# A change to a kernel

A Trainium2 kernel in raw Bass. Each change is traced through the code before it is run; then its result is given, and at the end why.

## The inputs

From the reference program:

~~~python
kernel_name = 'mk_dlrm_tower_d1_rec_r8_48d76f'
~~~

The reference program's inputs, by name, type and shape:

~~~text
dense_ctx: float32 [1024, 16]
ids: int32 [1024, 40]
tbl_0: float32 [1250, 64]
tbl_1: float32 [1250, 64]
tbl_2: float32 [1250, 64]
tbl_3: float32 [1000, 64]
tbl_4: float32 [125000, 64]
tbl_5: float32 [125000, 64]
tbl_6: float32 [1250, 64]
tbl_7: float32 [125000, 64]
tbl_8: float32 [1250, 64]
tbl_9: float32 [12500, 64]
tbl_10: float32 [12500, 64]
tbl_11: float32 [1250, 64]
tbl_12: float32 [12500, 64]
tbl_13: float32 [1000, 64]
tbl_14: float32 [12500, 64]
tbl_15: float32 [12500, 64]
tbl_16: float32 [12500, 64]
tbl_17: float32 [1000, 64]
tbl_18: float32 [12500, 64]
tbl_19: float32 [1000, 64]
tbl_20: float32 [1250, 64]
tbl_21: float32 [1000, 64]
tbl_22: float32 [1250, 64]
tbl_23: float32 [1250, 64]
tbl_24: float32 [1250, 64]
tbl_25: float32 [1250, 64]
tbl_26: float32 [1250, 64]
tbl_27: float32 [1000, 64]
tbl_28: float32 [1250, 64]
tbl_29: float32 [1250, 64]
tbl_30: float32 [1000, 64]
tbl_31: float32 [1250, 64]
tbl_32: float32 [1250, 64]
tbl_33: float32 [1250, 64]
tbl_34: float32 [1000, 64]
tbl_35: float32 [1250, 64]
tbl_36: float32 [1250, 64]
tbl_37: float32 [1000, 64]
tbl_38: float32 [1000, 64]
tbl_39: float32 [1000, 64]
W_top1: float32 [796, 512]
b_top1: float32 [512]
W_top2: float32 [512, 256]
b_top2: float32 [256]
W_top3: float32 [256, 1]
L0_rec_kernel: float32 [64, 780, 64]
~~~

## The kernel

This version passes the check below.

~~~python
from contextlib import ExitStack
import numpy as np
import concourse.bass as bass
from concourse import mybir
P = 128
FIELDS, EMBED, BATCH = 40, 64, 1024
DENSE, HID1, HID2 = 16, 512, 256
BLOCKS = FIELDS // 2
HALF = 512
HALVES = BATCH // HALF
BTILES = BATCH // P
QUAD = 4
GROUP = 16 * QUAD
CHUNK = 4
STEP_COLS = 2 * P
TABLE_ROWS = [1250, 1250, 1250, 1000, 125000, 125000, 1250, 125000, 1250, 12500, 12500, 1250, 12500, 1000,
              12500, 12500, 12500, 1000, 12500, 1000, 1250, 1000, 1250, 1250, 1250, 1250, 1250, 1000, 1250,
              1250, 1000, 1250, 1250, 1250, 1000, 1250, 1250, 1000, 1000, 1000]
HOT_BLOCKS = 2
HOT_FIELDS = 2 * HOT_BLOCKS
HOT_TILES = -(-min(TABLE_ROWS) // P)
SMALL = [f for f in range(FIELDS) if TABLE_ROWS[f] <= HOT_TILES * P][:HOT_FIELDS]
ORDER = SMALL + [f for f in range(FIELDS) if f not in SMALL]
RAW_RING, X_RING, Y_RING = 4, 2, 8
R_RING, HL_RING = 2, 2
def pair_index(i, j):
    return i * (2 * FIELDS - i - 1) // 2 + (j - i - 1)
def plan():
    steps, tiles = [], []
    for n in range(BLOCKS):
        if n % 2:
            steps.append(("diag", n, n, len(tiles)))
            tiles.append([(2 * n - 2, 2 * n - 1), (2 * n, 2 * n + 1)])
        for m in range(n):
            steps.append(("full", n, m, len(tiles)))
            tiles.append([(2 * m, 2 * n), (2 * m + 1, 2 * n)])
            tiles.append([(2 * m, 2 * n + 1), (2 * m + 1, 2 * n + 1)])
    return steps, tiles
STEPS, TILES = plan()
NSTEPS, NTILES = len(STEPS), len(TILES)
CHUNKS = NSTEPS // CHUNK
QUADS = -(-NTILES // QUAD)
GROUPS = -(-NTILES // GROUP)
DENSE_ROW = P - DENSE
SEL = 32 - 2
assert NSTEPS % CHUNK == 0
def z_row(q):
    return q // GROUP, 32 * (q % QUAD) + 2 * ((q % GROUP) // QUAD)
def sum_place(i):
    return QUAD * (i // HALVES) + QUAD + 1 + 2 * (i % HALVES)
AHEAD = 4
LOW = 4
MID = 6
def turn_steps():
    first = [next((s for s, x in enumerate(STEPS) if x[1] == n), 0) for n in range(BLOCKS)]
    out = [0, 0]
    for n in range(2, BLOCKS):
        ahead = 0 if n <= LOW else 2 if n < MID else AHEAD
        out.append(first[n] - ahead)
    return out
TURN = turn_steps()
LO_LATER = 2
LOW_AT = [min(TURN[n] + LO_LATER, next((s for s, q in enumerate(STEPS) if q[1] == n), 0)) for n in range(BLOCKS)]
X_POOL = 8
K_POOL = 10
CALM = 36
PER_STEP = 2
def gather_plan():
    out = [[] for _ in range(NSTEPS)]
    units = [(n, t, f) for n in range(HOT_BLOCKS + RAW_RING, BLOCKS) for t in range(BTILES) for f in range(2)]
    for s in range(NSTEPS):
        while units and TURN[units[0][0] - RAW_RING] <= s and (s < CALM or len(out[s]) < PER_STEP):
            out[s].append(units.pop(0))
    assert not units
    for s, us in enumerate(out):
        assert all(s < TURN[n] or s < CALM for n, _, _ in us)
    return out
GATHERS = gather_plan()
def build(nc, dense_t, ids, hot_ids, hot_tables, tables, w1, b1, w2, b2, w3, kstream, consts, out):
    F32, F32R, I32 = mybir.dt.float32, mybir.dt.float32r, mybir.dt.int32
    ALU, ACT = mybir.AluOpType, mybir.ActivationFunctionType
    with ExitStack() as ctx:
        def sb(name, shape, dt=F32):
            return ctx.enter_context(nc.sbuf_tensor(name, shape, dt))
        def sem(name):
            return ctx.enter_context(nc.semaphore(name))
        cst = sb("cst", [P, P + SEL + 32 + HOT_TILES])
        ident = cst[:, 0:P]
        sel = cst[:, P:P + SEL + 32]
        hot_row = cst[:, P + SEL + 32:]
        idx = sb("idx", [P, BTILES, FIELDS], I32)
        raw = sb("raw", [P, RAW_RING, BTILES, P])
        emb = sb("emb", [P, BLOCKS, BATCH])
        diag_emb = sb("diag_emb", [P, BATCH])
        x = sb("x", [P, X_RING, 2, BATCH], F32R)
        low = sb("low", [P, BATCH], F32R)
        k_raw = sb("k_raw", [P, R_RING, CHUNK, STEP_COLS])
        k_hi = sb("k_hi", [P, HL_RING, CHUNK, STEP_COLS], F32R)
        k_lo = sb("k_lo", [P, HL_RING, CHUNK, STEP_COLS], F32R)
        y = sb("y", [P, Y_RING, BATCH])
        with ExitStack() as early:
            def hot(name, shape, dt=F32):
                return early.enter_context(nc.sbuf_tensor(name, shape, dt))
            hot_raw = hot("hot_raw", [P, 2, HOT_TILES, EMBED])
            hot_idx = hot("hot_idx", [P, 2, BATCH], I32)
            hot_w = hot("hot_w", [P, 2, HOT_TILES, 2 * EMBED], F32R)
            onehot = hot("onehot", [P, 2, BATCH], F32R)
        z = sb("z", [P, GROUPS, BATCH])
        w3_sb = sb("w3_sb", [P, HID2 // P])
        b1_sb = sb("b1_sb", [P, HID1 // P])
        b2_sb = sb("b2_sb", [P, HID2 // P])
        out_sb = y[0:1, 0, :]
        w1_sb = raw[:, :, :, :].rearrange("p r t c -> p (r t c)")[:, 0:GROUPS * HID1].rearrange(
            "p (g n) -> p g n", g=GROUPS)
        w2_sb = emb[:, BLOCKS - 1, :].rearrange("p (k n) -> p k n", n=HID2)
        h1 = emb[:, 0:HID1 // P, :]
        h2 = emb[:, HID1 // P:HID1 // P + HID2 // P, :]
        prod = [ctx.enter_context(nc.psum_tensor(f"prod{i}", [P, BATCH], F32)) for i in range(2)]
        zsum = ctx.enter_context(nc.psum_tensor("zsum", [P, BATCH], F32))
        turned = ctx.enter_context(nc.psum_tensor("turned", [P, BATCH], F32))
        idx_in = sem("idx_in")
        const_in = sem("const_in")
        small_in = sem("small_in")
        w1_in = sem("w1_in")
        w2_in = sem("w2_in")
        gathered = [sem(f"gathered{i}") for i in range(RAW_RING)]
        hot_in = [sem(f"hot_in{i}") for i in range(2)]
        hot_hi = sem("hot_hi")
        hot_lo = sem("hot_lo")
        onehot_ready = sem("onehot_ready")
        onehot_used = sem("onehot_used")
        looked = [turned, prod[0], prod[1]]
        hot_low_saved = sem("hot_low_saved")
        hot_summed = sem("hot_summed")
        k_in = [sem(f"k_in{i}") for i in range(R_RING)]
        khi_ready = sem("khi_ready")
        klo_ready = sem("klo_ready")
        block_turned = sem("block_turned")
        emb_ready = sem("emb_ready")
        block_saved = sem("block_saved")
        xhi_ready = sem("xhi_ready")
        high_ready = sem("high_ready")
        low_ready = sem("low_ready")
        xlo_ready = sem("xlo_ready")
        prod_ready = sem("prod_ready")
        y_ready = sem("y_ready")
        half_summed = sem("half_summed")
        z_saved = sem("z_saved")
        h_acc = sem("h_acc")
        h_ready = sem("h_ready")
        out_done = sem("out_done")
        def steps_tiles(s):
            return STEPS[s][3] if s < NSTEPS else NTILES
        def tiles_before_block(n):
            return next((STEPS[s][3] for s in range(NSTEPS) if STEPS[s][1] >= n), NTILES)
        block = ctx.enter_context(nc.Block())
        @block.sync
        def _(sp):
            sp.dma_start(idx[:, :, :], ids.rearrange("(t p) f -> p t f", p=P)).then_inc(idx_in, 16)
            def load_hot(f):
                if f >= 2:
                    sp.wait_ge(onehot_ready, HOT_TILES * (f - 1))
                sp.dma_start(hot_raw[:, f % 2, :, :], hot_tables[f]).then_inc(hot_in[f % 2], 16)
                sp.dma_start(hot_idx[:, f % 2, :], hot_ids[f, :].partition_broadcast(P)).then_inc(hot_in[f % 2], 16)
            load_hot(0)
            sp.dma_start(cst[:, :], consts).then_inc(const_in, 16)
            load_hot(1)
            for c in range(CHUNKS):
                if c == R_RING:
                    for f in range(2, HOT_FIELDS):
                        load_hot(f)
                if c >= R_RING:
                    sp.wait_ge(klo_ready, c - R_RING + 1)
                for h in range(2):
                    sp.dma_start(k_raw[64 * h:64 * h + 64, c % R_RING, :, :],
                                 kstream[:, c, :, :]).then_inc(k_in[c % R_RING], 16)
                if c == 2:
                    sp.dma_start(w3_sb[:, :], w3).then_inc(small_in, 16)
                    sp.dma_start(b1_sb[:, :], b1).then_inc(small_in, 16)
                    sp.dma_start(b2_sb[:, :], b2).then_inc(small_in, 16)
            sp.wait_ge(block_turned, BLOCKS - HOT_BLOCKS)
            sp.dma_start(w1_sb, w1).then_inc(w1_in, 16)
            sp.dma_start(z[DENSE_ROW:P, GROUPS - 1, :], dense_t).then_inc(small_in, 16)
            sp.wait_ge(xlo_ready, 2 * (BLOCKS - HOT_BLOCKS))
            sp.dma_start(w2_sb, w2).then_inc(w2_in, 16)
            sp.wait_ge(h_ready, 2 * (HID1 // P + HID2 // P) + HALVES)
            sp.dma_start(out, out_sb).then_inc(out_done, 16)
            sp.wait_ge(out_done, 16)
        def split_weights(eng, c):
            eng.wait_ge(khi_ready, c + 1)
            eng.tensor_tensor(k_lo[:, c % HL_RING, :, :], k_raw[:, c % R_RING, :, :],
                              k_hi[:, c % HL_RING, :, :].bitcast(F32), ALU.subtract).then_inc(klo_ready, 1)
        def split_block(eng, n):
            eng.wait_ge(emb_ready, n + 1 - HOT_BLOCKS)
            eng.wait_ge(high_ready, n + 1 - HOT_BLOCKS)
            eng.tensor_tensor(low[:, :], emb[:, n, :], low[:, :].bitcast(F32), ALU.subtract).then_inc(low_ready, 1)
        @block.gpsimd
        def _(pool):
            def gather(n, t, f):
                field = ORDER[2 * n + f]
                pool.indirect_dma_start(
                    raw[:, (n - HOT_BLOCKS) % RAW_RING, t, EMBED * f:EMBED * (f + 1)], None, tables[field],
                    bass.IndirectOffsetOnAxis(ap=idx[:, t, field:field + 1], axis=0),
                ).then_inc(gathered[(n - HOT_BLOCKS) % RAW_RING], 16)
            pool.wait_ge(idx_in, 16)
            for n in range(HOT_BLOCKS, HOT_BLOCKS + RAW_RING):
                for t in range(BTILES):
                    for f in range(2):
                        gather(n, t, f)
            for s in range(NSTEPS):
                c = s // CHUNK + 1
                if s % CHUNK == 2 and max(2, K_POOL) <= c < CHUNKS:
                    split_weights(pool, c)
                for nn in range(X_POOL, BLOCKS):
                    if TURN[nn] == s:
                        split_block(pool, nn)
                for n, t, f in GATHERS[s]:
                    if (t, f) == (0, 0):
                        pool.wait_ge(block_turned, n + 1 - HOT_BLOCKS - RAW_RING)
                    gather(n, t, f)
        @block.tensor
        def _(pe):
            pe.wait_ge(const_in, 16)
            def turn(n):
                slot, turn_no = (n - HOT_BLOCKS) % RAW_RING, (n - HOT_BLOCKS) // RAW_RING
                pe.wait_ge(gathered[slot], 16 * 2 * BTILES * (turn_no + 1))
                if n:
                    pe.wait_ge(block_saved, n)
                for t in range(BTILES):
                    last = pe.transpose(turned[:, P * t:P * (t + 1)], raw[:, slot, t, :], ident)
                last.then_inc(block_turned, 1)
            def look_up(n):
                for i in range(2 * n, 2 * n + 2):
                    if i >= len(looked):
                        pe.wait_ge(hot_summed, i + 1 - len(looked))
                    pe.wait_ge(hot_lo, i + 1)
                    for t in range(HOT_TILES):
                        pe.wait_ge(onehot_ready, HOT_TILES * i + t + 1)
                        for h in range(HALVES):
                            cols = slice(HALF * h, HALF * (h + 1))
                            last = pe.matmul(looked[i % 3][:, cols], hot_w[:, i % 2, t, :], onehot[:, t % 2, cols],
                                             start=(t == 0), stop=(t == HOT_TILES - 1))
                        last.then_inc(onehot_used, 1)
            def product(q, passes):
                if q >= 2:
                    pe.wait_ge(y_ready, q - 1)
                acc = prod[q % 2]
                for i, (w, mov) in enumerate(passes):
                    for h in range(HALVES):
                        last = pe.matmul(acc[:, HALF * h:HALF * (h + 1)], w, mov[:, HALF * h:HALF * (h + 1)],
                                         start=(i == 0), stop=(i == len(passes) - 1))
                last.then_inc(prod_ready, 1)
            def reduce_quad(k, h):
                tiles = range(QUAD * k, min(QUAD * (k + 1), NTILES))
                g, slot = QUAD * k // GROUP, (QUAD * k % GROUP) // QUAD
                if slot == 0 and g:
                    pe.wait_ge(z_saved, HALVES * (g - 1) + h + 1)
                pe.wait_ge(y_ready, tiles[-1] + 1)
                for q in tiles:
                    c = 32 * (q % QUAD)
                    last = pe.matmul(zsum[c:c + 32, HALF * h:HALF * (h + 1)],
                                     sel[:, SEL - 2 * slot:SEL - 2 * slot + 32],
                                     y[:, q % Y_RING, HALF * h:HALF * (h + 1)],
                                     start=(slot == 0), stop=(q + QUAD >= min(NTILES, GROUP * (g + 1))),
                                     tile_position=(0, c))
                last.then_inc(half_summed, 1)
            def reduce_due(q, sums):
                while sum_place(sums) == q:
                    reduce_quad(sums // HALVES, sums % HALVES)
                    sums += 1
                return sums
            look_up(0)
            look_up(1)
            pe.wait_ge(hot_summed, HOT_FIELDS - 1)
            sums = 0
            for s, (kind, n, m, q) in enumerate(STEPS):
                for nn in range(2, BLOCKS):
                    if TURN[nn] == s:
                        turn(nn)
                c = s // CHUNK
                if s % CHUNK == 0:
                    pe.wait_ge(klo_ready, c + 1)
                if s == 0 or STEPS[s - 1][1] != n:
                    if n < HOT_BLOCKS:
                        pe.wait_ge(xhi_ready, 2 * (n + 1))
                    else:
                        pe.wait_ge(xlo_ready, 2 * (n - HOT_BLOCKS + 1))
                hi, lo = (k[:, c % HL_RING, s % CHUNK, :] for k in (k_hi, k_lo))
                if kind == "full":
                    for f in range(2):
                        cols = slice(P * f, P * (f + 1))
                        mov = x[:, n % X_RING, f, :]
                        product(q + f, [(hi[:, cols], mov), (lo[:, cols], mov)])
                        sums = reduce_due(q + f, sums)
                else:
                    passes = []
                    for f in range(2):
                        cols = slice(P * f, P * (f + 1))
                        mov = x[:, (n - 1 + f) % X_RING, 1, :]
                        passes += [(hi[:, cols], mov), (lo[:, cols], mov)]
                    product(q, passes)
                    sums = reduce_due(q, sums)
            while sums < HALVES * QUADS:
                reduce_quad(sums // HALVES, sums % HALVES)
                sums += 1
            pe.wait_ge(small_in, 16 * 4)
            pe.wait_ge(w1_in, 16)
            pe.wait_ge(w2_in, 16)
            banks = [prod[0][:, 0:HALF], prod[0][:, HALF:], prod[1][:, 0:HALF], prod[1][:, HALF:]]
            accs = 0
            def layer(w, src, rows, h, k_tiles, out_rows, need):
                nonlocal accs
                pe.wait_ge(*need)
                if accs >= 4:
                    pe.wait_ge(h_ready, accs - 3)
                for k in range(k_tiles):
                    last = pe.matmul(banks[accs % 4][0:out_rows, :], w[:, k, rows],
                                     src[:, k, HALF * h:HALF * (h + 1)], start=(k == 0), stop=(k == k_tiles - 1))
                last.then_inc(h_acc, 1)
                accs += 1
            for h in range(HALVES):
                for m in range(HID1 // P):
                    layer(w1_sb, z, slice(P * m, P * (m + 1)), h, GROUPS, P, (z_saved, HALVES * (GROUPS - 1) + h + 1))
            for h in range(HALVES):
                for m in range(HID2 // P):
                    layer(w2_sb, h1, slice(P * m, P * (m + 1)), h, HID1 // P, P, (h_ready, HID1 // P * (h + 1)))
            w3_v = w3_sb[:, :].rearrange("p (k o) -> p k o", o=1)
            for h in range(HALVES):
                layer(w3_v, h2, slice(0, 1), h, HID2 // P, 1, (h_ready, 2 * HID1 // P + HID2 // P * (h + 1)))
        @block.scalar
        def _(act):
            def split_k(c):
                act.wait_ge(k_in[c % R_RING], 32 * (c // R_RING + 1))
                if c >= HL_RING:
                    act.wait_ge(prod_ready, steps_tiles(CHUNK * (c - HL_RING + 1)))
                act.copy(k_hi[:, c % HL_RING, :, :], k_raw[:, c % R_RING, :, :]).then_inc(khi_ready, 1)
            def save_block(n):
                act.wait_ge(block_turned, n + 1 - HOT_BLOCKS)
                if n >= X_RING:
                    act.wait_ge(prod_ready, tiles_before_block(n - 1) + (n % 2 == 0))
                act.copy(low[:, :], turned[:, :]).then_inc(high_ready, 1)
                act.copy(emb[:, n, :], turned[:, :]).then_inc(emb_ready, 1)
                for f in range(2):
                    rows = slice(64 * f, 64 * f + 64)
                    act.copy(x[rows, n % X_RING, f, :], turned[rows, :]).then_inc(xhi_ready, 1)
                r = slice(64 * (n % 2), 64 * (n % 2) + 64)
                if n >= 2 and n % 2 == 0:
                    act.wait_ge(y_ready, tiles_before_block(n - 1) + 1)
                act.copy(diag_emb[r, :], turned[0:64, :]).then_inc(block_saved, 1)
            def save_low(n):
                act.wait_ge(low_ready, n + 1 - HOT_BLOCKS)
                for f in range(2):
                    act.copy(x[64 - 64 * f:128 - 64 * f, n % X_RING, f, :],
                             low[64 * f:64 * f + 64, :].bitcast(F32)).then_inc(xlo_ready, 1)
            def last_sum(i):
                return HALVES * (min(GROUP // QUAD * (i // HALVES + 1), QUADS) - 1) + i % HALVES
            def save_z(i):
                g, h = i // HALVES, slice(HALF * (i % HALVES), HALF * (i % HALVES + 1))
                act.wait_ge(half_summed, last_sum(i) + 1)
                rows = P if g < GROUPS - 1 else DENSE_ROW
                act.copy(z[0:rows, g, h], zsum[0:rows, h]).then_inc(z_saved, 1)
            def split_hot(f):
                act.wait_ge(hot_in[f % 2], 32 * (f // 2 + 1))
                if f >= 2:
                    act.wait_ge(onehot_used, HOT_TILES * (f - 1))
                act.copy(hot_w[:, f % 2, :, 0:EMBED], hot_raw[:, f % 2, :, :]).then_inc(hot_hi, 1)
            def save_hot(n):
                for f in range(2):
                    i = 2 * n + f
                    rows = slice(64 * f, 64 * f + 64)
                    if 1 < i + 1 < HOT_FIELDS:
                        split_hot(i + 1)
                    act.wait_ge(onehot_used, HOT_TILES * (i + 1))
                    act.copy(x[:, n % X_RING, f, :], looked[i % 3][:, :]).then_inc(xhi_ready, 1)
                    act.copy(emb[rows, n, :], looked[i % 3][64:128, :]).then_inc(hot_low_saved, 1)
                act.wait_ge(hot_summed, 2 * n + 1)
                act.copy(diag_emb[64 * (n % 2):64 * (n % 2) + 64, :], emb[0:64, n, :]).then_inc(block_saved, 1)
            split_hot(0)
            split_hot(1)
            save_hot(0)
            split_k(0)
            save_hot(1)
            split_k(1)
            groups = 0
            for s in range(NSTEPS):
                if s % CHUNK == 2 and s // CHUNK + 1 >= 2 and s // CHUNK + 1 < CHUNKS:
                    split_k(s // CHUNK + 1)
                for nn in range(2, BLOCKS):
                    if TURN[nn] == s:
                        save_block(nn)
                    if LOW_AT[nn] == s:
                        save_low(nn)
                while groups < HALVES * GROUPS and sum_place(last_sum(groups)) < steps_tiles(s + 1):
                    save_z(groups)
                    groups += 1
            while groups < HALVES * GROUPS:
                save_z(groups)
                groups += 1
            banks = [prod[0][:, 0:HALF], prod[0][:, HALF:], prod[1][:, 0:HALF], prod[1][:, HALF:]]
            accs = 0
            for dst, bias, mtiles in ((h1, b1_sb, HID1 // P), (h2, b2_sb, HID2 // P)):
                for h in range(HALVES):
                    for m in range(mtiles):
                        act.wait_ge(h_acc, accs + 1)
                        act.activation(dst[:, m, HALF * h:HALF * (h + 1)], banks[accs % 4], ACT.Relu,
                                       bias=bias[:, m:m + 1]).then_inc(h_ready, 1)
                        accs += 1
            for h in range(HALVES):
                act.wait_ge(h_acc, accs + 1)
                act.copy(out_sb[:, HALF * h:HALF * (h + 1)], banks[accs % 4][0:1, :]).then_inc(h_ready, 1)
                accs += 1
        @block.vector
        def _(dve):
            def multiply(q, e):
                dve.wait_ge(prod_ready, q + 1)
                if q >= Y_RING:
                    dve.wait_ge(half_summed, HALVES * ((q - Y_RING) // QUAD + 1))
                dve.tensor_tensor(y[:, q % Y_RING, :], prod[q % 2][:, :], e, ALU.mult).then_inc(y_ready, 1)
            def add_hot(i):
                rows = slice(64 * (i % 2), 64 * (i % 2) + 64)
                dve.wait_ge(hot_low_saved, i + 1)
                dve.tensor_tensor(emb[rows, i // 2, :], looked[i % 3][0:64, :], emb[rows, i // 2, :],
                                  ALU.add).then_inc(hot_summed, 1)
            dve.wait_ge(const_in, 16)
            for i in range(HOT_FIELDS):
                dve.wait_ge(hot_hi, i + 1)
                dve.tensor_tensor(hot_w[:, i % 2, :, EMBED:], hot_raw[:, i % 2, :, :],
                                  hot_w[:, i % 2, :, 0:EMBED].bitcast(F32), ALU.subtract).then_inc(hot_lo, 1)
                for t in range(HOT_TILES):
                    if i and t == 5:
                        add_hot(i - 1)
                    if HOT_TILES * i + t >= 2:
                        dve.wait_ge(onehot_used, HOT_TILES * i + t - 1)
                    dve.tensor_scalar(onehot[:, t % 2, :], hot_idx[:, i % 2, :], hot_row[:, t:t + 1], None,
                                      ALU.is_equal).then_inc(onehot_ready, 1)
            add_hot(HOT_FIELDS - 1)
            split_weights(dve, 0)
            split_weights(dve, 1)
            for s, (kind, n, m, q) in enumerate(STEPS):
                c = s // CHUNK + 1
                if s % CHUNK == 2 and 2 <= c < min(K_POOL, CHUNKS):
                    split_weights(dve, c)
                for nn in range(HOT_BLOCKS, X_POOL):
                    if TURN[nn] == s:
                        split_block(dve, nn)
                if kind == "full":
                    if m < HOT_BLOCKS:
                        dve.wait_ge(hot_summed, 2 * m + 2)
                    else:
                        dve.wait_ge(emb_ready, m + 1 - HOT_BLOCKS)
                    for f in range(2):
                        multiply(q + f, emb[:, m, :])
                else:
                    dve.wait_ge(block_saved, n + 1)
                    multiply(q, diag_emb[:, :])
def kernel(**inputs):
    import concourse.bacc as bacc
    from concourse.bass_utils import run_bass_kernel_spmd
    a = {k: np.asarray(v) for k, v in inputs.items()}
    K = a["L0_rec_kernel"]
    kstream = np.zeros((EMBED, NSTEPS, 2, 2, EMBED), K.dtype)
    def weights(i, j):
        a, b = ORDER[i], ORDER[j]
        return K[:, pair_index(a, b)] if a < b else K[:, pair_index(b, a)].T
    for s, (kind, n, m, q) in enumerate(STEPS):
        if kind == "full":
            for f in range(2):
                for r in range(2):
                    kstream[:, s, f, r] = weights(*TILES[q + f][r])
        else:
            for f in range(2):
                kstream[:, s, f, f] = weights(*TILES[q][f])
    kstream = kstream.reshape(EMBED, CHUNKS, CHUNK, STEP_COLS)
    W1 = a["W_top1"]
    w1 = np.zeros((P, GROUPS, HID1), W1.dtype)
    for q, pairs in enumerate(TILES):
        g, row = z_row(q)
        for r in range(2):
            w1[row + r, g] = W1[pair_index(*sorted(ORDER[i] for i in pairs[r]))]
    w1[DENSE_ROW:, GROUPS - 1] = W1[-DENSE:]
    consts = np.zeros((P, P + SEL + 32 + HOT_TILES), np.float32)
    consts[:, P + SEL + 32:] = np.arange(P * HOT_TILES).reshape(P, HOT_TILES)
    hot_tables = np.zeros((HOT_FIELDS, P * HOT_TILES, EMBED), K.dtype)
    for i, f in enumerate(SMALL):
        hot_tables[i, 0:TABLE_ROWS[f]] = a[f"tbl_{f}"]
    consts[:, 0:P] = np.eye(P, dtype=np.float32)
    for r in range(2):
        consts[64 * r:64 * r + 64, P + SEL + r] = 1.0
    def chunks(w, n):
        return np.ascontiguousarray(w.reshape(n, P, -1).transpose(1, 0, 2))
    arrays = {
        "dense_t": np.ascontiguousarray(a["dense_ctx"].T),
        "ids": a["ids"],
        "hot_ids": np.ascontiguousarray(a["ids"].T[SMALL]),
        "hot_tables": hot_tables.reshape(HOT_FIELDS, P, HOT_TILES, EMBED),
        "w1": w1,
        "b1": np.ascontiguousarray(a["b_top1"].reshape(-1, P).T),
        "w2": chunks(a["W_top2"], HID1 // P),
        "b2": np.ascontiguousarray(a["b_top2"].reshape(-1, P).T),
        "w3": np.ascontiguousarray(a["W_top3"].reshape(-1, P).T),
        "kstream": kstream,
        "consts": consts,
    }
    for f in ORDER[HOT_FIELDS:]:
        arrays[f"tbl_{f}"] = a[f"tbl_{f}"]
    nc = bacc.Bacc("TRN2", target_bir_lowering=False, num_devices=1)
    h = {k: nc.dram_tensor(k, v.shape, mybir.dt.from_np(v.dtype), kind="ExternalInput").ap()
         for k, v in arrays.items()}
    out = nc.dram_tensor("out", (BATCH, 1), mybir.dt.float32, kind="ExternalOutput").ap()
    build(nc, h["dense_t"], h["ids"], h["hot_ids"], h["hot_tables"],
          {f: h[f"tbl_{f}"] for f in ORDER[HOT_FIELDS:]}, h["w1"], h["b1"], h["w2"],
          h["b2"], h["w3"], h["kstream"], h["consts"], out.rearrange("b o -> o b"))
    got = run_bass_kernel_spmd(nc, [arrays], core_ids=[0])
    return got.results[0]["out"]
~~~

## The check

Each version is built for the chip and then run in the instruction-level simulator with its race detector on. The run must end, and the outputs must be finite and agree with the reference within bounds. A version can fail by a data race, a semaphore race, a deadlock, NaN or inf, wrong values, a read of memory that it has not written, or a refusal by the build. The simulator fills memory that was never written with NaN and refuses most reads of bytes that still belong to an earlier tile.

## Change 1, to the kernel above

~~~diff
--- before.py
+++ after.py
@@ -11,7 +11,7 @@
 BTILES = BATCH // P
 QUAD = 4
 GROUP = 16 * QUAD
-CHUNK = 4
+CHUNK = 2
 STEP_COLS = 2 * P
 TABLE_ROWS = [1250, 1250, 1250, 1000, 125000, 125000, 1250, 125000, 1250, 12500, 12500, 1250, 12500, 1000,
               12500, 12500, 12500, 1000, 12500, 1000, 1250, 1000, 1250, 1250, 1250, 1250, 1250, 1000, 1250,
@@ -21,8 +21,9 @@
 HOT_TILES = -(-min(TABLE_ROWS) // P)
 SMALL = [f for f in range(FIELDS) if TABLE_ROWS[f] <= HOT_TILES * P][:HOT_FIELDS]
 ORDER = SMALL + [f for f in range(FIELDS) if f not in SMALL]
-RAW_RING, X_RING, Y_RING = 4, 2, 8
-R_RING, HL_RING = 2, 2
+RAW_RING, X_RING, Y_RING = 4, 3, 8
+KPOS = 1
+R_RING, HL_RING = 2, 3
 def pair_index(i, j):
     return i * (2 * FIELDS - i - 1) // 2 + (j - i - 1)
 def plan():
@@ -49,20 +50,21 @@
 def sum_place(i):
     return QUAD * (i // HALVES) + QUAD + 1 + 2 * (i % HALVES)
 AHEAD = 4
-LOW = 4
-MID = 6
+EARLY = [2,2,2,4,4,5]
 def turn_steps():
     first = [next((s for s, x in enumerate(STEPS) if x[1] == n), 0) for n in range(BLOCKS)]
     out = [0, 0]
     for n in range(2, BLOCKS):
-        ahead = 0 if n <= LOW else 2 if n < MID else AHEAD
+        ahead = EARLY[n - 2] if n - 2 < len(EARLY) else AHEAD
         out.append(first[n] - ahead)
     return out
 TURN = turn_steps()
 LO_LATER = 2
 LOW_AT = [min(TURN[n] + LO_LATER, next((s for s, q in enumerate(STEPS) if q[1] == n), 0)) for n in range(BLOCKS)]
-X_POOL = 8
-K_POOL = 10
+FIRST = [next((s for s, q in enumerate(STEPS) if q[1] == n), 0) for n in range(BLOCKS)]
+DIAG_AT = [FIRST[n] if n % 2 == 0 else max(LOW_AT[n], FIRST[n - 1] + 1) for n in range(BLOCKS)]
+X_POOL = 10
+K_POOL = 24
 CALM = 36
 PER_STEP = 2
 def gather_plan():
@@ -137,7 +139,7 @@
         klo_ready = sem("klo_ready")
         block_turned = sem("block_turned")
         emb_ready = sem("emb_ready")
-        block_saved = sem("block_saved")
+        diag_saved = sem("diag_saved")
         xhi_ready = sem("xhi_ready")
         high_ready = sem("high_ready")
         low_ready = sem("low_ready")
@@ -208,8 +210,8 @@
                     for f in range(2):
                         gather(n, t, f)
             for s in range(NSTEPS):
-                c = s // CHUNK + 1
-                if s % CHUNK == 2 and max(2, K_POOL) <= c < CHUNKS:
+                c = s // CHUNK + HL_RING - 1
+                if s % CHUNK == KPOS and K_POOL <= c < CHUNKS:
                     split_weights(pool, c)
                 for nn in range(X_POOL, BLOCKS):
                     if TURN[nn] == s:
@@ -224,8 +226,10 @@
             def turn(n):
                 slot, turn_no = (n - HOT_BLOCKS) % RAW_RING, (n - HOT_BLOCKS) // RAW_RING
                 pe.wait_ge(gathered[slot], 16 * 2 * BTILES * (turn_no + 1))
-                if n:
-                    pe.wait_ge(block_saved, n)
+                if n == HOT_BLOCKS:
+                    pe.wait_ge(hot_summed, HOT_FIELDS)
+                else:
+                    pe.wait_ge(xhi_ready, 2 * n)
                 for t in range(BTILES):
                     last = pe.transpose(turned[:, P * t:P * (t + 1)], raw[:, slot, t, :], ident)
                 last.then_inc(block_turned, 1)
@@ -314,13 +318,15 @@
                 if accs >= 4:
                     pe.wait_ge(h_ready, accs - 3)
                 for k in range(k_tiles):
+                    if w is w1_sb and k == k_tiles - 1:
+                        pe.wait_ge(z_saved, HALVES * (GROUPS - 1) + h + 1)
                     last = pe.matmul(banks[accs % 4][0:out_rows, :], w[:, k, rows],
                                      src[:, k, HALF * h:HALF * (h + 1)], start=(k == 0), stop=(k == k_tiles - 1))
                 last.then_inc(h_acc, 1)
                 accs += 1
             for h in range(HALVES):
                 for m in range(HID1 // P):
-                    layer(w1_sb, z, slice(P * m, P * (m + 1)), h, GROUPS, P, (z_saved, HALVES * (GROUPS - 1) + h + 1))
+                    layer(w1_sb, z, slice(P * m, P * (m + 1)), h, GROUPS, P, (z_saved, HALVES * (GROUPS - 1)))
             for h in range(HALVES):
                 for m in range(HID2 // P):
                     layer(w2_sb, h1, slice(P * m, P * (m + 1)), h, HID1 // P, P, (h_ready, HID1 // P * (h + 1)))
@@ -337,16 +343,16 @@
             def save_block(n):
                 act.wait_ge(block_turned, n + 1 - HOT_BLOCKS)
                 if n >= X_RING:
-                    act.wait_ge(prod_ready, tiles_before_block(n - 1) + (n % 2 == 0))
+                    act.wait_ge(prod_ready, tiles_before_block(n - X_RING + 1) + ((n - X_RING) % 2 == 0))
                 act.copy(low[:, :], turned[:, :]).then_inc(high_ready, 1)
                 act.copy(emb[:, n, :], turned[:, :]).then_inc(emb_ready, 1)
                 for f in range(2):
                     rows = slice(64 * f, 64 * f + 64)
                     act.copy(x[rows, n % X_RING, f, :], turned[rows, :]).then_inc(xhi_ready, 1)
-                r = slice(64 * (n % 2), 64 * (n % 2) + 64)
+            def save_diag(n):
                 if n >= 2 and n % 2 == 0:
                     act.wait_ge(y_ready, tiles_before_block(n - 1) + 1)
-                act.copy(diag_emb[r, :], turned[0:64, :]).then_inc(block_saved, 1)
+                act.copy(diag_emb[64 * (n % 2):64 * (n % 2) + 64, :], emb[0:64, n, :]).then_inc(diag_saved, 1)
             def save_low(n):
                 act.wait_ge(low_ready, n + 1 - HOT_BLOCKS)
                 for f in range(2):
@@ -373,23 +379,27 @@
                     act.wait_ge(onehot_used, HOT_TILES * (i + 1))
                     act.copy(x[:, n % X_RING, f, :], looked[i % 3][:, :]).then_inc(xhi_ready, 1)
                     act.copy(emb[rows, n, :], looked[i % 3][64:128, :]).then_inc(hot_low_saved, 1)
-                act.wait_ge(hot_summed, 2 * n + 1)
-                act.copy(diag_emb[64 * (n % 2):64 * (n % 2) + 64, :], emb[0:64, n, :]).then_inc(block_saved, 1)
             split_hot(0)
             split_hot(1)
             save_hot(0)
-            split_k(0)
             save_hot(1)
-            split_k(1)
+            for c in range(HL_RING - 1):
+                split_k(c)
+            for n in range(HOT_BLOCKS):
+                act.wait_ge(hot_summed, 2 * n + 1)
+                save_diag(n)
             groups = 0
             for s in range(NSTEPS):
-                if s % CHUNK == 2 and s // CHUNK + 1 >= 2 and s // CHUNK + 1 < CHUNKS:
-                    split_k(s // CHUNK + 1)
+                if s % CHUNK == KPOS and s // CHUNK + HL_RING - 1 < CHUNKS:
+                    split_k(s // CHUNK + HL_RING - 1)
                 for nn in range(2, BLOCKS):
                     if TURN[nn] == s:
                         save_block(nn)
                     if LOW_AT[nn] == s:
                         save_low(nn)
+                for nn in range(HOT_BLOCKS, BLOCKS):
+                    if DIAG_AT[nn] == s:
+                        save_diag(nn)
                 while groups < HALVES * GROUPS and sum_place(last_sum(groups)) < steps_tiles(s + 1):
                     save_z(groups)
                     groups += 1
@@ -434,11 +444,11 @@
                     dve.tensor_scalar(onehot[:, t % 2, :], hot_idx[:, i % 2, :], hot_row[:, t:t + 1], None,
                                       ALU.is_equal).then_inc(onehot_ready, 1)
             add_hot(HOT_FIELDS - 1)
-            split_weights(dve, 0)
-            split_weights(dve, 1)
+            for c in range(HL_RING - 1):
+                split_weights(dve, c)
             for s, (kind, n, m, q) in enumerate(STEPS):
-                c = s // CHUNK + 1
-                if s % CHUNK == 2 and 2 <= c < min(K_POOL, CHUNKS):
+                c = s // CHUNK + HL_RING - 1
+                if s % CHUNK == KPOS and c < K_POOL:
                     split_weights(dve, c)
                 for nn in range(HOT_BLOCKS, X_POOL):
                     if TURN[nn] == s:
@@ -451,7 +461,7 @@
                     for f in range(2):
                         multiply(q + f, emb[:, m, :])
                 else:
-                    dve.wait_ge(block_saved, n + 1)
+                    dve.wait_ge(diag_saved, n + 1)
                     multiply(q, diag_emb[:, :])
 def kernel(**inputs):
     import concourse.bacc as bacc
~~~

### Trace

1. The diff in order.
- `CHUNK` 4→2: `CHUNKS` 100, k buffer shapes.
- `X_RING` 3, `HL_RING` 3, new `KPOS` = 1: slots of `x`, `k_hi`, `k_lo`.
- `EARLY` replaces `LOW`/`MID`: `TURN`, `LOW_AT`, `GATHERS`.
- `FIRST`, `DIAG_AT`, `X_POOL` 10, `K_POOL` 24: who splits and when.
- `block_saved` becomes `diag_saved`.
- Pool: chunk index `s // CHUNK + HL_RING - 1`.
- PE `turn`: waits on `hot_summed` or `xhi_ready`.
- PE `layer`: the `z_saved` wait is divided.
- ACT: `save_block` has a new `prod_ready` count; `save_diag` reads `emb` instead of `turned`; preamble reordered.
- DVE: two preamble splits, then the rest at odd steps.

2. Space: `x` grows 16→24 KiB, `k_raw` shrinks 8→4, `k_hi` and `k_lo` 8→6 each. The net change is 0 bytes.

3. Schedule. First steps of n=1..10: 0, 2, 4, 8, 12, 18, 24, 32, 40, 50; later 19 starts at 180, and `NSTEPS` is 200. `TURN` for 2..10 is 0, 2, 6, 8, 14, 19, 28, 36, 46; `LOW_AT` is 2, 4, 8, 10, 16, 21, 30, 38, 48. Gathers for blocks 6..12 land at steps 0, 2, 6, 8, 14, 19, 28; block 13 spreads over 36..43, ahead of its turn at 80. The asserts hold.

4. Is `x` overwritten early? `tiles_before_block(n - X_RING + 1) + ((n - X_RING) % 2 == 0)`: n=3 waits for 0+1, the diag step that reads block 0. n=4 waits for 3, all of block 1. n=5 waits for block 2 plus the diag step of block 3. n=19 waits for block 16 plus the diag of 17. The last reader of the slot is covered each time.

5. Is `turned` overwritten early? `turn(2)` waits `hot_summed` 4, and add 3 follows `hot_low_saved` 4, hence ACT's copies too. `turn(3)` waits `xhi_ready` 6, the last copies of `save_block(2)` out of `turned`. `save_diag` no longer reads it. Closed.

6. Single `low`: at step 2 ACT runs `save_low(2)` before `save_block(3)` by the loop over `nn`; at step 8 block 4's low precedes block 5. `low_ready` changes engine at n=10, but Pool's split needs `high_ready` 9, issued by ACT after `save_low(9)` waited for DVE's eighth increment. Ordered.

7. `save_diag` reads `emb[0:64, n, :]`, written by ACT. For n≥2, `save_low(n)` comes between and waits `low_ready`, whose producer waited `emb_ready`; n=0,1 wait `hot_summed` 1 and 3. `diag_emb` order is 2 at step 2, 3 at 4, 4 at 8, 5 at 10; the even ones wait `y_ready` past the previous diag, so both halves are free.

8. `w2_sb` aliases `emb[:, 19, :]`. Can its load strike while `save_diag(19)` reads? SP's `xlo_ready` 36 is raised at step 178, before that copy. But SP first issues load 99, which waits `klo_ready` 98. That needs split 97, hence ACT's `split_k(97)` at step 191, behind the diag copy on a strict FIFO engine (the Trainium skill's PSUM page). Closed by program order.

9. `layer`: `z_saved` 12 covers groups 0..5, and the inner wait 13 or 14 covers group 6. `prod` banks are free because PE already waited `y_ready` 390 in its final reductions.

10. Deadlock: at step 0 ACT needs only `turn(2)`; step 2 on PE needs `xlo_ready` 2, which ACT gives before `save_block(3)`. `split_k(3)` at step 3 waits 3 products, those of steps 0 and 1. No cycle appears.

11. `klo_ready` is incremented by DVE for c<24 and by Pool for c≥24. Is split 23 ordered before split 24? DVE runs split 23 where `s // 2 + 2 == 23` and s is odd: step 43, before that step's multiplies. Pool's split 24 waits `khi_ready` 25, from ACT's `split_k(24)` at step 45. That waits `prod_ready >= steps_tiles(CHUNK * (c - HL_RING + 1))` = `steps_tiles(44)`. Tiles: 76 precede step 40; 40 is tile 76, 41 is 77–78, 42 is 79–80, 43 is 81–82; so the value is 83. `product(82)` waits `y_ready` 81, tiles 0..80, the end of step 42. DVE's split 23 comes after that point, so this path does not order it.

12. Other paths: `k_in` for chunk 24 follows SP's wait `klo_ready` 23, only splits 0..22. ACT's `save_z` sums end at tile 63; its `low_ready` and diag waits are older. Pool's waits on `block_turned` are for step 36. None reaches split 23. Before the change, split 10 needed products through step 35, hence multiplies of step 34, behind split 9 at step 34: ordered. The new placement loses that by one step.

13. Who consumes the ambiguity? PE's wait for 24 at step 46 comes after `y_ready` waits reaching step 44, so DVE's split 23 is already behind it. SP has no such wait: load 25 waits `klo_ready` 24, which 23 DVE increments plus Pool's split 24 can meet. It then overwrites `k_raw` slot 1 while split 23 may still read slot 1. Real time favours DVE finishing first, so values would likely survive, but no line orders it.

14. Weighing: buffers, turns, diag and tail close. The handover of `klo_ready` from DVE to Pool at chunk 24 leaves two engines' increments unordered before SP's wait for 24. The forecast is a semaphore race; the consequent `k_raw` data race is its second face.

Verdict before the run: it fails with a semaphore race (chance of passing: 22 in 100).

### Result

The version failed with a data race.

~~~text
RaceCondition: Single-core race (core 0)
WRITE(low) without proper synchronization with prior op READ(low) which is Activation instruction #22, but this WRITE is only synchronized with Activation instructions through #20.
Prior Instruction I-4967 : ACT TensorCopy wait:S[low_ready]>=1 out=[dt.float32r@x_set+397312:[[6144, 64], [1, 1024]]] in=[dt.float32@low_set:[[1024, 64], [1, 1024]]]  update:S[xlo_ready]++1
Current Instruction I-4971 : ACT TensorCopy wait:S[prod_ready]>=1 out=[dt.float32r@low_set:[[1024, 128], [1, 1024]]] in=[dt.float32@turned_set:[[1024, 128], [1, 1024]]]  update:S[high_ready]++1
~~~

## Why change 1 failed

Another version passed the same check. Against the failing version:

~~~diff
--- before.py
+++ after.py
@@ -50,7 +50,7 @@
 def sum_place(i):
     return QUAD * (i // HALVES) + QUAD + 1 + 2 * (i % HALVES)
 AHEAD = 4
-EARLY = [2,2,2,4,4,5]
+EARLY = [2,2,1,3,4,6]
 def turn_steps():
     first = [next((s for s, x in enumerate(STEPS) if x[1] == n), 0) for n in range(BLOCKS)]
     out = [0, 0]
@@ -64,7 +64,7 @@
 FIRST = [next((s for s, q in enumerate(STEPS) if q[1] == n), 0) for n in range(BLOCKS)]
 DIAG_AT = [FIRST[n] if n % 2 == 0 else max(LOW_AT[n], FIRST[n - 1] + 1) for n in range(BLOCKS)]
 X_POOL = 10
-K_POOL = 24
+K_POOL = 26
 CALM = 36
 PER_STEP = 2
 def gather_plan():
@@ -189,6 +189,8 @@
             sp.dma_start(out, out_sb).then_inc(out_done, 16)
             sp.wait_ge(out_done, 16)
         def split_weights(eng, c):
+            if c == K_POOL:
+                eng.wait_ge(klo_ready, c)
             eng.wait_ge(khi_ready, c + 1)
             eng.tensor_tensor(k_lo[:, c % HL_RING, :, :], k_raw[:, c % R_RING, :, :],
                               k_hi[:, c % HL_RING, :, :].bitcast(F32), ALU.subtract).then_inc(klo_ready, 1)
@@ -344,6 +346,8 @@
                 act.wait_ge(block_turned, n + 1 - HOT_BLOCKS)
                 if n >= X_RING:
                     act.wait_ge(prod_ready, tiles_before_block(n - X_RING + 1) + ((n - X_RING) % 2 == 0))
+                if n > HOT_BLOCKS:
+                    act.wait_ge(xlo_ready, 2 * (n - HOT_BLOCKS))
                 act.copy(low[:, :], turned[:, :]).then_inc(high_ready, 1)
                 act.copy(emb[:, n, :], turned[:, :]).then_inc(emb_ready, 1)
                 for f in range(2):
~~~

The message pairs two ACT copies. I-4967 is the `f` = 0 copy of `save_low(2)`: offset 397312 is 64·6144 + 4096, slot 2 of `x`. It reads `low`. I-4971 is `act.copy(low[:, :], turned[:, :])` in `save_block(3)`, shown by `prod_ready` >= 1. With `EARLY`, `LOW_AT[2]` = 2 and `TURN[3]` = 2, so both run in ACT's step 2, one after the other.

By the message, being earlier on the same engine does not count: the write needs a semaphore path from the read's completion, and had one only through #20. `prod_ready` 1 is the first diagonal product. `block_turned` 2 comes from `turn(3)`, which PE issues at step 2 before `pe.wait_ge(xlo_ready, 2 * (n - HOT_BLOCKS + 1))`.

The passing kernel used `TURN[3]` = 4, so PE had met `xlo_ready` 2 at step 2 and `block_turned` carried it. `TURN[5]` = `FIRST[4]` = 8 likely repeats the fault.

The repair's `act.wait_ge(xlo_ready, 2 * (n - HOT_BLOCKS))` supplies the missing order, a real cure. `EARLY` alone would not: `TURN[3]` stays 2 and `TURN[7]` becomes 18 = `FIRST[6]`.

Chip harm is unsettled: the Trainium skill's PSUM page calls ScalarE's queue strict FIFO.

The trace in hindsight. Step 6 had the exact pair: "at step 2 ACT runs `save_low(2)` before `save_block(3)` by the loop over `nn`", and likewise for blocks 4 and 5 at step 8. It closed on issue order, without tracing which semaphore tells `save_block(3)` that the read of `low` has completed. Its two waits, `block_turned` 2 and `prod_ready` 1, both lead to PE work issued ahead of the `xlo_ready` 2 wait, as the printed loop shows with `turn(nn)` above that wait. Step 10 noted that wait at step 2, yet did not compare its place with `turn(3)`. Step 14's "buffers, turns, diag and tail close" is therefore false for `low`, and the reported data race is not the semaphore race that it forecast.

Steps 11 to 13 recount correctly: 83 tiles, multiplies through tile 80, split 23 still open. That handover was not reported here; whether it would fail alone is not run. The passing version closes it: `if c == K_POOL:` makes Pool wait for `klo_ready` 26, with `K_POOL` = 26.

Step 8's program-order argument differs, resting on a later ACT instruction's increment; those lines stay in the version that passed.

To carry over. When a schedule constant moves a buffer's rewrite up to its last read on the same ScalarE queue, trace a semaphore path from that read's completion to the write; in this kernel the path ran through PE's `xlo_ready` wait and vanished once `turn` was issued before it.
